# A change to a kernel

A Trainium2 kernel in raw Bass. Each change is traced through the code before it is run; then its result is given, and at the end why.

## The inputs

The reference program's inputs, by name, type and shape:

~~~text
r_bottom_output: float32 [512, 128]
ids: int32 [512, 26]
tbl_0: float32 [125000, 128]
tbl_1: float32 [1000, 128]
tbl_2: float32 [1000, 128]
tbl_3: float32 [12500, 128]
tbl_4: float32 [1000, 128]
tbl_5: float32 [1000, 128]
tbl_6: float32 [12500, 128]
tbl_7: float32 [1250, 128]
tbl_8: float32 [12500, 128]
tbl_9: float32 [12500, 128]
tbl_10: float32 [12500, 128]
tbl_11: float32 [1000, 128]
tbl_12: float32 [1250, 128]
tbl_13: float32 [1000, 128]
tbl_14: float32 [1000, 128]
tbl_15: float32 [12500, 128]
tbl_16: float32 [1000, 128]
tbl_17: float32 [12500, 128]
tbl_18: float32 [1250, 128]
tbl_19: float32 [12500, 128]
tbl_20: float32 [12500, 128]
tbl_21: float32 [1250, 128]
tbl_22: float32 [1000, 128]
tbl_23: float32 [1000, 128]
tbl_24: float32 [1000, 128]
tbl_25: float32 [1000, 128]
W_top1: float32 [479, 512]
b_top1: float32 [512]
W_top2: float32 [512, 256]
b_top2: float32 [256]
W_top3: float32 [256, 1]
~~~

## The kernel

This version passes the check below.

~~~python
import concourse.bass as bass
from concourse import mybir
from contextlib import ExitStack
BATCH, DIM, TABLES = 512, 128, 26
FEATURES = TABLES + 1
SLOTS = 32
TILE = 128
TILES = BATCH // TILE
HID1, HID2 = 512, 256
TURN = 4
STRIPS = 4
STRIP_ITEMS = TILE // STRIPS
BANDS = (FEATURES - 1) // 2
FIRSTS_PER_CHUNK = 9
CHUNKS = FEATURES // FIRSTS_PER_CHUNK
CHUNK_ROWS = FIRSTS_PER_CHUNK * BANDS
BIAS_ROW = CHUNK_ROWS
SMALL = [1, 2, 4, 5, 11, 13, 14, 16, 22, 23, 24, 25]
BIG = [7, 12]
BIG_COUPLES = [2]
PICKED = SMALL[:4] + BIG + SMALL[4:]
PICKS = len(PICKED)
COUPLES = PICKS // 2
GATHERED = [f for f in range(TABLES) if f not in PICKED]
ORDER = PICKED + GATHERED
SMALL_ROWS, BIG_ROWS = 1000, 1250
RPP, BIG_RPP = -(-SMALL_ROWS // 128), -(-BIG_ROWS // 128)
RAWS = 3
WARM_UP = 14
HALF = RPP // 2
FIRST_G = 1 + PICKS
TURNS = [list(range(i, min(i + TURN, FEATURES))) for i in range(FIRST_G, FEATURES, TURN)]
NT = len(TURNS)
def rpp(i):
    return BIG_RPP if i // 2 in BIG_COUPLES else RPP
def places(i):
    half = rpp(i) // 2
    return list(range(half, rpp(i))) + list(range(1, half)) + [0]
def dve_onehots(j):
    return sum((2 if k == 0 else 1) * (rpp(2 * k) - 1) for k in range(j))
def act_onehots(j):
    return sum(2 if k == 0 else 1 for k in range(j))
AFTER_PICK = {2: [(0, 0)], 3: [(0, 1)], 4: [(0, 2)], 6: [(1, 0)], 7: [(1, 1)], 8: [(1, 2)], 10: [(2, 0)], 11: [(2, 1)],
              13: [(2, 2)]}
TAIL_TURNS = [(3, 0), ("z", 0), (3, 1), ("z", 1), (3, 2), ("z", 2), ("z", 3)]
TURN_ORDER = [rows for i in range(PICKS) for rows in AFTER_PICK.get(i, [])] + TAIL_TURNS
PLACE = {what: n for n, what in enumerate(TURN_ORDER)}
BY_ACT = [n < len(TURN_ORDER) - len(TAIL_TURNS) for n in range(len(TURN_ORDER))]
COPIES = [BY_ACT[:n + 1].count(BY_ACT[n]) for n in range(len(TURN_ORDER))]
def dlrm_tower(nc, bottom_turned, ids, picked_ids, picked, tables, w1, w2, b2, w3, out):
    f32, f32r, i32 = mybir.dt.float32, mybir.dt.float32r, mybir.dt.int32
    ALU, ACT = mybir.AluOpType, mybir.ActivationFunctionType
    with ExitStack() as ctx:
        def sb(name, shape, dt=f32):
            return ctx.enter_context(nc.sbuf_tensor(name, shape, dt))
        def ps(name, shape):
            return ctx.enter_context(nc.psum_tensor(name, shape, f32))
        def sem(name):
            return ctx.enter_context(nc.semaphore(name))
        ids_all = sb("ids_all", [128, TILES, TABLES], i32)
        ids_wide = [sb(f"ids_wide{i}", [128, 2, BATCH], i32) for i in range(2)]
        row_int = sb("row_int", [128, RPP + BIG_RPP], i32)
        row_of = sb("row_of", [128, RPP + BIG_RPP])
        minus_row = sb("minus_row", [128, RPP + BIG_RPP])
        distance = sb("distance", [128, 2, BATCH])
        table_raw = [sb(f"table_raw{i}", [128, BIG_RPP, DIM]) for i in range(RAWS)]
        table_hi = [sb(f"table_hi{i}", [128, BIG_RPP, DIM], f32r) for i in range(2)]
        table_lo = [sb(f"table_lo{i}", [128, BIG_RPP, DIM], f32r) for i in range(2)]
        onehot = [sb(f"onehot{i}", [128, RPP, 2, BATCH], f32r) for i in range(2)]
        bottom_t = sb("bottom_t", [128, BATCH])
        rows = [sb(f"rows{i}", [128, FEATURES - FIRST_G, DIM]) for i in range(2)]
        features = sb("features", [128, BATCH // 2, FEATURES, 2])
        grams = sb("grams", [128, FEATURES - 1 + BANDS, SLOTS])
        bands = [sb(f"bands{i}", [128, CHUNKS, CHUNK_ROWS]) for i in range(2)]
        pairs = [sb(f"pairs{i}", [128, CHUNKS, TILE]) for i in range(2)]
        ident = sb("ident", [128, 128])
        with nc.sbuf_tensor("onehot_far", [128, BIG_RPP - RPP, 2, BATCH], f32r) as onehot_far:
            pass
        w1_sb = sb("w1_sb", [128, CHUNKS + 1, HID1])
        w2_sb = sb("w2_sb", [128, HID1 // 128, HID2])
        b2_sb = sb("b2_sb", [128, HID2 // 128])
        w3_sb = sb("w3_sb", [128, HID2 // 128])
        h1 = sb("h1", [128, HID1 // 128, TILE])
        h2 = sb("h2", [128, HID2 // 128, TILE])
        y_sb = distance[0:1, 0, :]
        turn_ps = [ps(f"turn_ps{i}", [128, TURN, TILE]) for i in range(2)]
        prod_ps = [ps(f"prod_ps{i}", [128, STRIP_ITEMS, SLOTS]) for i in range(2)]
        mlp_ps = [ps(f"mlp_ps{i}", [128, 4, TILE]) for i in range(2)]
        pick_ps = mlp_ps
        def first_row(i):
            return RPP if rpp(i) > RPP else 0
        def onehot_of(i, c):
            if c < RPP:
                return onehot[i // 2 % 2][:, c, :, :]
            return onehot_far[:, c - RPP, :, :]
        ids_in = sem("ids_in")
        first_wide_in = sem("first_wide_in")
        wide_in = [sem(f"wide_in{i}") for i in range(2)]
        first_half_in = sem("first_half_in")
        first_hi_ready = sem("first_hi_ready")
        first_lo_ready = sem("first_lo_ready")
        table_in = [sem(f"table_in{i}") for i in range(RAWS)]
        bottom_in = sem("bottom_in")
        w1_in = sem("w1_in")
        mlp_in = sem("mlp_in")
        rows_in = [[sem(f"rows_in{i}_{g}") for g in range(NT)] for i in range(2)]
        ident_zero = sem("ident_zero")
        ident_ready = sem("ident_ready")
        row_int_ready = sem("row_int_ready")
        row_of_ready = sem("row_of_ready")
        minus_row_ready = sem("minus_row_ready")
        distance_ready = sem("distance_ready")
        onehot_act = sem("onehot_act")
        hi_ready = sem("hi_ready")
        lo_ready = sem("lo_ready")
        onehot_ready = sem("onehot_ready")
        picked_done = sem("picked_done")
        picks_ready = sem("picks_ready")
        fills_ready = sem("fills_ready")
        warm_ready = sem("warm_ready")
        bottom_ready = sem("bottom_ready")
        turned = sem("turned")
        turn_dve = sem("turn_dve")
        turn_act = sem("turn_act")
        prods_done = sem("prods_done")
        grams_ready = sem("grams_ready")
        bands_ready = sem("bands_ready")
        h1_done = sem("h1_done")
        h1_ready = sem("h1_ready")
        h2_done = sem("h2_done")
        h2_ready = sem("h2_ready")
        y_done = sem("y_done")
        y_ready = sem("y_ready")
        out_done = sem("out_done")
        block = ctx.enter_context(nc.Block())
        @block.sync
        def _(sp):
            sp.dma_start(ids_all[:], ids).then_inc(ids_in, 16)
            sp.dma_start(table_raw[0][:, HALF:RPP, :], picked[0][:, HALF:RPP, :]).then_inc(first_half_in, 16)
            sp.dma_start(table_raw[0][:, 0:HALF, :], picked[0][:, 0:HALF, :]).then_inc(table_in[0], 16)
            sp.dma_start(ids_wide[0][:, 1, :], picked_ids[0][1].partition_broadcast(128)).then_inc(wide_in[0], 16)
            for i in range(1, PICKS):
                if i % 2 == 1 and i + 1 < PICKS:
                    j = (i + 1) // 2
                    if j >= 2:
                        sp.wait_ge(onehot_ready, dve_onehots(j - 1))
                        sp.wait_ge(distance_ready, act_onehots(j - 1))
                    sp.dma_start(ids_wide[j % 2][:], picked_ids[j].partition_broadcast(128)).then_inc(wide_in[j % 2], 16)
                if i >= RAWS:
                    sp.wait_ge(lo_ready, i - RAWS + 1)
                    sp.wait_ge(hi_ready, i - RAWS + 1)
                sp.dma_start(table_raw[i % RAWS][:, 0:rpp(i), :], picked[i]).then_inc(table_in[i % RAWS], 16)
                if i == 2:
                    sp.dma_start(bottom_t[:], bottom_turned).then_inc(bottom_in, 16)
            sp.wait_ge(picked_done, 2 * BIG_COUPLES[-1] + 2)
            for c in range(CHUNKS + 1):
                sp.dma_start(w1_sb[:, c, :], w1[128 * c:128 * c + 128, :]).then_inc(w1_in, 16)
            sp.dma_start(w2_sb[:], w2.rearrange("(c p) n -> p c n", p=128)).then_inc(mlp_in, 16)
            sp.dma_start(b2_sb[:], b2).then_inc(mlp_in, 16)
            sp.dma_start(w3_sb[:], w3).then_inc(mlp_in, 16)
            sp.wait_ge(y_ready, TILES)
            sp.dma_start(out.rearrange("b n -> n b"), y_sb).then_inc(out_done, 16)
            sp.wait_ge(out_done, 16)
        @block.gpsimd
        def _(pool):
            nc.gpsimd.iota(row_int[:, 0:RPP], pattern=[[1, RPP]], base=0, channel_multiplier=RPP
                           ).then_inc(row_int_ready, 1)
            nc.gpsimd.iota(row_int[:, RPP:], pattern=[[1, BIG_RPP]], base=0, channel_multiplier=BIG_RPP
                           ).then_inc(row_int_ready, 1)
            nc.gpsimd.memset(ident[:], 0.0).then_inc(ident_zero, 1)
            pool.wait_ge(ident_zero, 1)
            nc.gpsimd.affine_select(out=ident[:], in_=ident[:], compare_op=ALU.not_equal, fill=1.0, base=0,
                                    pattern=[[-1, 128]], channel_multiplier=1).then_inc(ident_ready, 1)
            pool.wait_ge(ids_in, 16)
            for t in range(TILES):
                for g, turn in enumerate(TURNS):
                    if t >= 2:
                        pool.wait_ge(turned, PLACE[(t - 2, g)] + 1)
                    for slot in turn:
                        table = ORDER[slot - 1]
                        nc.gpsimd.indirect_dma_start(
                            out=rows[t % 2][:, slot - FIRST_G, :], out_offset=None, in_=tables[table],
                            in_offset=bass.IndirectOffsetOnAxis(ap=ids_all[:, t, table:table + 1], axis=0),
                        ).then_inc(rows_in[t % 2][g], 16)
        def copy_turned(engine_copy, n):
            what, part = TURN_ORDER[n]
            if what == "z":
                return engine_copy(pairs[part % 2][0:CHUNK_ROWS, :, :], turn_ps[n % 2][0:CHUNK_ROWS, 0:CHUNKS, :])
            slots = TURNS[part]
            dst = features[:, bass.ts(what, TILE // 2), slots[0]:slots[-1] + 1, :].rearrange("p b f i -> p f b i")
            return engine_copy(dst, turn_ps[n % 2][:, 0:len(slots), :].rearrange("p f (b i) -> p f b i", i=2))
        @block.vector
        def _(dve):
            def low_half(i, begin, end):
                return nc.vector.tensor_tensor(table_lo[i % 2][:, begin:end, :], table_raw[i % RAWS][:, begin:end, :],
                                               table_hi[i % 2][:, begin:end, :].bitcast(f32), ALU.subtract)
            def pick_operands(i):
                j = i // 2
                if i == 0:
                    dve.wait_ge(first_wide_in, 16)
                elif i == 1 or i % 2 == 0:
                    dve.wait_ge(wide_in[j % 2], 16 * (j // 2 + 1))
                if i % 2 == 0 and j >= 2:
                    dve.wait_ge(picked_done, 2 * (j - 1))
                for c in places(i)[:-1]:
                    row = row_of[:, first_row(i) + c:first_row(i) + c + 1]
                    if j == 0:
                        nc.vector.tensor_scalar(onehot[0][:, c, i, :], ids_wide[0][:, i, :], row,
                                                None, ALU.is_equal).then_inc(onehot_ready, 1)
                    elif i % 2 == 0:
                        nc.vector.tensor_scalar(onehot_of(i, c), ids_wide[j % 2][:], row,
                                                None, ALU.is_equal).then_inc(onehot_ready, 1)
                if i == 0:
                    dve.wait_ge(first_half_in, 16)
                    dve.wait_ge(first_hi_ready, 1)
                    low_half(0, HALF, RPP).then_inc(first_lo_ready, 1)
                dve.wait_ge(table_in[i % RAWS], 16 * (i // RAWS + 1))
                dve.wait_ge(hi_ready, i + 1)
                if i >= 2:
                    dve.wait_ge(picked_done, i - 1)
                low_half(i, 0, HALF if i == 0 else rpp(i)).then_inc(lo_ready, 1)
            def turn_out(n):
                dve.wait_ge(turned, n + 1)
                copy_turned(nc.vector.tensor_copy, n).then_inc(turn_dve, 1)
            def grams_out(t):
                dve.wait_ge(prods_done, t + 1)
                by_second = prod_ps[t % 2][:].rearrange("p m c -> p c m")
                if t >= 1:
                    dve.wait_ge(bands_ready, 2 * t)
                nc.vector.transpose(grams[:, 0:FEATURES - 1, :], by_second[:, 1:FEATURES, :]
                                    ).then_inc(grams_ready, 1)
                nc.vector.transpose(grams[:, FEATURES - 1:, :], by_second[:, 0:BANDS, :]
                                    ).then_inc(grams_ready, 1)
            nc.vector.memset(h1[:, 0, :], 0.0).then_inc(warm_ready, 1)
            dve.wait_ge(row_int_ready, 2)
            nc.vector.tensor_copy(row_of[:], row_int[:]).then_inc(row_of_ready, 1)
            for i in range(2):
                nc.vector.memset(pairs[i][96:128, :, :], 1.0).then_inc(fills_ready, 1)
                nc.vector.memset(prod_ps[i][:], 0.0).then_inc(fills_ready, 1)
            dve.wait_ge(row_of_ready, 1)
            for i in range(PICKS):
                pick_operands(i)
            dve.wait_ge(fills_ready, 4)
            grams_out(0)
            turn_out(PLACE[(3, 0)])
            turn_out(PLACE[("z", 0)])
            grams_out(1)
            turn_out(PLACE[(3, 1)])
            turn_out(PLACE[("z", 1)])
            grams_out(2)
            turn_out(PLACE[(3, 2)])
            turn_out(PLACE[("z", 2)])
            grams_out(3)
            turn_out(PLACE[("z", 3)])
        @block.scalar
        def _(act):
            def table_high(i):
                j = i // 2
                minus = minus_row[:, first_row(i):first_row(i) + 1]
                if i == 0:
                    act.wait_ge(first_wide_in, 16)
                elif i == 1 or i % 2 == 0:
                    act.wait_ge(wide_in[j % 2], 16 * (j // 2 + 1))
                if i % 2 == 0 and j >= 1:
                    act.wait_ge(onehot_act, act_onehots(j))
                if j == 0:
                    nc.scalar.activation(distance[:, i, :], ids_wide[0][:, i, :], ACT.Abs, bias=minus
                                         ).then_inc(distance_ready, 1)
                elif i % 2 == 0:
                    nc.scalar.activation(distance[:], ids_wide[j % 2][:], ACT.Abs, bias=minus
                                         ).then_inc(distance_ready, 1)
                if i == 0:
                    act.wait_ge(first_half_in, 16)
                    nc.scalar.copy(table_hi[0][:, HALF:RPP, :], table_raw[0][:, HALF:RPP, :]
                                   ).then_inc(first_hi_ready, 1)
                act.wait_ge(table_in[i % RAWS], 16 * (i // RAWS + 1))
                if i >= 2:
                    act.wait_ge(picked_done, i - 1)
                end = HALF if i == 0 else rpp(i)
                nc.scalar.copy(table_hi[i % 2][:, 0:end, :], table_raw[i % RAWS][:, 0:end, :]).then_inc(hi_ready, 1)
                if j == 0:
                    act.wait_ge(distance_ready, i + 1)
                    nc.scalar.activation(onehot[0][:, 0, i, :], distance[:, i, :], ACT.Relu, bias=1.0, scale=-4.0
                                         ).then_inc(onehot_act, 1)
                elif i % 2 == 0:
                    act.wait_ge(distance_ready, act_onehots(j + 1))
                    if j >= 2:
                        act.wait_ge(picked_done, 2 * (j - 1))
                    nc.scalar.activation(onehot[j % 2][:, 0, :, :], distance[:], ACT.Relu, bias=1.0, scale=-4.0
                                         ).then_inc(onehot_act, 1)
            def pick_out(i):
                act.wait_ge(picked_done, i + 1)
                nc.scalar.copy(features[:, :, 1 + i, :],
                               pick_ps[i % 2][:].rearrange("p a (b i) -> p (a b) i", i=2)
                               ).then_inc(picks_ready, 1)
            def turn_out(n):
                act.wait_ge(turned, n + 1)
                copy_turned(nc.scalar.copy, n).then_inc(turn_act, 1)
            def bands_out(t):
                gram = grams[:]
                for half, (begin, end) in enumerate(((0, 1), (1, CHUNKS))):
                    act.wait_ge(grams_ready, 2 * t + half + 1)
                    band = bass.AP(gram.tensor, gram.offset + (SLOTS + 1) * FIRSTS_PER_CHUNK * begin,
                                   [gram.ap[0], [SLOTS + 1, FIRSTS_PER_CHUNK * (end - begin)], [SLOTS, BANDS]])
                    nc.scalar.copy(bands[t % 2][:, begin:end, :].rearrange("p q (f d) -> p (q f) d", d=BANDS), band
                                   ).then_inc(bands_ready, 1)
            def h1_out(t, bank):
                act.wait_ge(h1_done, 2 * t + bank + 1)
                nc.scalar.activation(h1[:, 2 * bank:2 * bank + 2, :], mlp_ps[bank][:, 0:2, :], ACT.Relu
                                     ).then_inc(h1_ready, 1)
            def h2_out(t, bank):
                act.wait_ge(h2_done, 2 * t + bank + 1)
                nc.scalar.activation(h2[:, bank, :], mlp_ps[bank][:, 2, :], ACT.Relu, bias=b2_sb[:, bank:bank + 1]
                                     ).then_inc(h2_ready, 1)
            def y_out(t):
                act.wait_ge(y_done, t + 1)
                nc.scalar.copy(y_sb[:, bass.ts(t, TILE)], mlp_ps[0][0:1, 3, :]).then_inc(y_ready, 1)
            act.dma_start(ids_wide[0][:, 0, :], picked_ids[0][0].partition_broadcast(128)).then_inc(first_wide_in, 16)
            act.wait_ge(row_int_ready, 2)
            nc.scalar.activation(minus_row[:], row_int[:], ACT.Copy, scale=-1.0).then_inc(minus_row_ready, 1)
            act.wait_ge(minus_row_ready, 1)
            for i in range(PICKS + 2):
                if i < PICKS:
                    table_high(i)
                if i == 3:
                    act.wait_ge(bottom_in, 16)
                    nc.scalar.copy(features[:, :, 0, :], bottom_t[:].rearrange("p (b i) -> p b i", i=2)).then_inc(bottom_ready, 1)
                for rows_of in AFTER_PICK.get(i - 2, []):
                    turn_out(PLACE[rows_of])
                if 1 <= i <= PICKS:
                    pick_out(i - 1)
            act.wait_ge(fills_ready, 4)
            act.wait_ge(mlp_in, 48)
            act.wait_ge(onehot_act, act_onehots(COUPLES))
            bands_out(0)
            bands_out(1)
            h1_out(0, 0)
            h1_out(0, 1)
            h2_out(0, 0)
            h2_out(0, 1)
            y_out(0)
            bands_out(2)
            h1_out(1, 0)
            h1_out(1, 1)
            h2_out(1, 0)
            h2_out(1, 1)
            y_out(1)
            bands_out(3)
            h1_out(2, 0)
            h1_out(2, 1)
            h2_out(2, 0)
            h2_out(2, 1)
            y_out(2)
            h1_out(3, 0)
            h1_out(3, 1)
            h2_out(3, 0)
            h2_out(3, 1)
            y_out(3)
        @block.tensor
        def _(pe):
            def pick(i):
                if i == 0:
                    pe.wait_ge(first_hi_ready, 1)
                else:
                    pe.wait_ge(hi_ready, i + 1)
                if i >= 2:
                    pe.wait_ge(picks_ready, i - 1)
                acc = pick_ps[i % 2][:].rearrange("p a b -> p (a b)")
                for n, c in enumerate(places(i)):
                    if i == 0 and n == HALF:
                        pe.wait_ge(hi_ready, 1)
                    before = dve_onehots(i // 2) + (RPP - 1 if i == 1 else 0)
                    if c == 0:
                        pe.wait_ge(onehot_act, i + 1 if i < 2 else act_onehots(i // 2 + 1))
                    elif i % 2 == 0 or i == 1:
                        pe.wait_ge(onehot_ready, before + n + 1)
                    nc.tensor.matmul(acc, table_hi[i % 2][:, c, :], onehot_of(i, c)[:, i % 2, :],
                                     start=(n == 0), stop=False)
                if i == 0:
                    pe.wait_ge(first_lo_ready, 1)
                else:
                    pe.wait_ge(lo_ready, i + 1)
                for n, c in enumerate(places(i)):
                    if i == 0 and n == HALF:
                        pe.wait_ge(lo_ready, 1)
                    last = nc.tensor.matmul(acc, table_lo[i % 2][:, c, :], onehot_of(i, c)[:, i % 2, :],
                                            start=False, stop=(n == rpp(i) - 1))
                last.then_inc(picked_done, 1)
            def copied(n):
                pe.wait_ge(turn_act if BY_ACT[n] else turn_dve, COPIES[n])
            def turn_bank_free(n):
                if n >= 2:
                    copied(n - 2)
            def turn(t, g):
                n = PLACE[(t, g)]
                pe.wait_ge(rows_in[t % 2][g], 16 * len(TURNS[g]) * (t // 2 + 1))
                turn_bank_free(n)
                for i, slot in enumerate(TURNS[g]):
                    last = nc.tensor.transpose(turn_ps[n % 2][:, i, :], rows[t % 2][:, slot - FIRST_G, :], ident[:])
                last.then_inc(turned, 1)
            def products(t, half):
                if half == 0:
                    for g in range(NT):
                        copied(PLACE[(t, g)])
                    if t >= 2:
                        pe.wait_ge(grams_ready, 2 * (t - 1))
                for m in range(STRIP_ITEMS // 2 * half, STRIP_ITEMS // 2 * (half + 1)):
                    for s in range(STRIPS):
                        b = TILE * t + STRIP_ITEMS * s + m
                        item = features[:, b // 2, :, b % 2]
                        last = nc.tensor.matmul(prod_ps[t % 2][32 * s:32 * s + FEATURES, m, 0:FEATURES],
                                                item, item, start=True, stop=True)
                if half == 1:
                    last.then_inc(prods_done, 1)
            def pairs_turn(t):
                n = PLACE[("z", t)]
                turn_bank_free(n)
                for q in range(CHUNKS):
                    if q < 2:
                        pe.wait_ge(bands_ready, 2 * t + q + 1)
                    last = nc.tensor.transpose(turn_ps[n % 2][0:CHUNK_ROWS, q, :], bands[t % 2][:, q, :], ident[:])
                last.then_inc(turned, 1)
            def layer1_units(t, n, c, start, stop):
                rhs = bottom_t[:, bass.ts(t, TILE)] if c == CHUNKS else pairs[t % 2][:, c, :]
                return nc.tensor.matmul(mlp_ps[n // 2][:, n % 2, :], w1_sb[:, c, 128 * n:128 * n + 128], rhs,
                                        start=start, stop=stop, skip_group_check=True)
            def layer1(t):
                for n in (2, 3, 0, 1):
                    if n == 0 and t >= 1:
                        pe.wait_ge(y_ready, t)
                    layer1_units(t, n, CHUNKS, n % 2 == 0, False)
                copied(PLACE[("z", t)])
                for n in range(4):
                    for c in range(CHUNKS):
                        last = layer1_units(t, n, c, False, c == CHUNKS - 1)
                    if n % 2 == 1:
                        last.then_inc(h1_done, 1)
            def layer2(t):
                for m in range(2):
                    for c in range(4):
                        if m == 0 and c % 2 == 0:
                            pe.wait_ge(h1_ready, 2 * t + c // 2 + 1)
                        last = nc.tensor.matmul(mlp_ps[m][:, 2, :], w2_sb[:, c, 128 * m:128 * m + 128], h1[:, c, :],
                                                start=(c == 0), stop=(c == 3))
                    last.then_inc(h2_done, 1)
            def layer3(t):
                for m in range(2):
                    pe.wait_ge(h2_ready, 2 * t + m + 1)
                    last = nc.tensor.matmul(mlp_ps[0][0:1, 3, :], w3_sb[:, m:m + 1], h2[:, m, :],
                                            start=(m == 0), stop=(m == 1))
                last.then_inc(y_done, 1)
            pe.wait_ge(warm_ready, 1)
            for _ in range(WARM_UP):
                nc.tensor.matmul(turn_ps[0][:, 0, :], h1[:, 0, :], h1[:, 0, :], start=True, stop=True)
            for i in range(PICKS):
                pick(i)
                for rows_of in AFTER_PICK.get(i, []):
                    if rows_of == (0, 0):
                        pe.wait_ge(ident_ready, 1)
                    turn(*rows_of)
            pe.wait_ge(fills_ready, 4)
            pe.wait_ge(bottom_ready, 1)
            pe.wait_ge(picks_ready, PICKS)
            products(0, 0)
            products(0, 1)
            turn(3, 0)
            products(1, 0)
            pairs_turn(0)
            products(1, 1)
            turn(3, 1)
            pe.wait_ge(w1_in, 16 * (CHUNKS + 1))
            pe.wait_ge(mlp_in, 48)
            layer1(0)
            products(2, 0)
            pairs_turn(1)
            layer2(0)
            layer3(0)
            products(2, 1)
            turn(3, 2)
            layer1(1)
            products(3, 0)
            pairs_turn(2)
            layer2(1)
            layer3(1)
            products(3, 1)
            layer1(2)
            pairs_turn(3)
            layer2(2)
            layer3(2)
            layer1(3)
            layer2(3)
            layer3(3)
_GATHERED = [f"tbl_{f}" for f in GATHERED]
def kernel(**inputs):
    import numpy as _np
    import concourse.bacc as _bacc
    from concourse import mybir as _mybir
    from concourse.bass_utils import run_bass_kernel_spmd as _run
    arrays = {n: _np.ascontiguousarray(inputs[n]) for n in ["W_top2"] + _GATHERED}
    arrays["bottom_turned"] = _np.ascontiguousarray(_np.asarray(inputs["r_bottom_output"]).T)
    for n in ("b_top2", "W_top3"):
        arrays[n] = _np.ascontiguousarray(_np.asarray(inputs[n]).reshape(HID2 // 128, 128).T)
    ids = _np.asarray(inputs["ids"])
    arrays["picked_ids"] = _np.ascontiguousarray(ids[:, PICKED].T).reshape(COUPLES, 2, BATCH)
    small = _np.zeros((len(SMALL), 128 * RPP, DIM), _np.float32)
    for i, f in enumerate(SMALL):
        small[i, :SMALL_ROWS] = _np.asarray(inputs[f"tbl_{f}"])
    arrays["picked_small"] = small.reshape(len(SMALL), 128, RPP, DIM)
    big = _np.zeros((len(BIG), 128 * BIG_RPP, DIM), _np.float32)
    for i, f in enumerate(BIG):
        big[i, :BIG_ROWS] = _np.asarray(inputs[f"tbl_{f}"])
    arrays["picked_big"] = big.reshape(len(BIG), 128, BIG_RPP, DIM)
    arrays["ids"] = _np.ascontiguousarray(ids.reshape(TILES, TILE, TABLES).transpose(1, 0, 2))
    w = _np.asarray(inputs["W_top1"])
    w1 = _np.zeros(((CHUNKS + 1) * 128, HID1), w.dtype)
    pair_row = _np.zeros((FEATURES, FEATURES), _np.int64)
    first, second = _np.triu_indices(FEATURES, k=1)
    pair_row[first, second] = pair_row[second, first] = _np.arange(len(first))
    feature = _np.array([0] + [1 + f for f in ORDER])
    one = _np.repeat(_np.arange(FEATURES), BANDS)
    other = (one + 1 + _np.tile(_np.arange(BANDS), FEATURES)) % FEATURES
    for q in range(CHUNKS):
        part = slice(CHUNK_ROWS * q, CHUNK_ROWS * (q + 1))
        w1[128 * q:128 * q + CHUNK_ROWS] = w[pair_row[feature[one[part]], feature[other[part]]]]
    w1[BIAS_ROW] = _np.asarray(inputs["b_top1"])
    w1[128 * CHUNKS:] = w[len(first):]
    arrays["W_top1"] = w1
    nc = _bacc.Bacc("TRN2", target_bir_lowering=False, num_devices=1)
    ap = {n: nc.dram_tensor(f"in_{n}_dram", a.shape, _mybir.dt.from_np(a.dtype), kind="ExternalInput").ap()
          for n, a in arrays.items()}
    out = nc.dram_tensor("out_0_dram", (BATCH, 1), _mybir.dt.float32, kind="ExternalOutput").ap()
    dlrm_tower(nc, ap["bottom_turned"], ap["ids"], ap["picked_ids"],
               [ap["picked_big"][BIG.index(f)] if f in BIG else ap["picked_small"][SMALL.index(f)] for f in PICKED],
               {f: ap[f"tbl_{f}"] for f in GATHERED}, ap["W_top1"], ap["W_top2"],
               ap["b_top2"], ap["W_top3"], out)
    r = _run(nc, [{f"in_{n}_dram": a for n, a in arrays.items()}], core_ids=[0])
    return r.results[0]["out_0_dram"]
~~~

## The check

Each version is built for the chip and then run in the instruction-level simulator with its race detector on. The run must end, and the outputs must be finite and agree with the reference within bounds. A version can fail by a data race, a semaphore race, a deadlock, NaN or inf, wrong values, a read of memory that it has not written, or a refusal by the build. The simulator fills memory that was never written with NaN and refuses most reads of bytes that still belong to an earlier tile. The race detector takes semaphore waits and drains, with what follows from them, as order. Queue order serves between TensorE's matmuls and transposes, except in the row-tile case below; on another engine it does not order a compute instruction's write after an earlier compute instruction's read, whatever the distance. It also counts as data races, when nothing orders them, two engines on one PSUM bank and 32-partition quadrant, reads included; two matmuls from different row tiles of one tiling mode into one bank and quadrant; and two Pool instructions in which different Q7 cores both read or both write the same 16 partitions, the cores being counted from each operand's start partition. A wait on an engine's compute instruction covers its earlier compute instructions. Most reads of SBUF or PSUM bytes last written under another tensor's name are refused, padding included.

## Change 1, to the kernel above

~~~diff
--- before.py
+++ after.py
@@ -20,28 +20,41 @@
 BIG_COUPLES = [2]
 PICKED = SMALL[:4] + BIG + SMALL[4:]
 PICKS = len(PICKED)
-COUPLES = PICKS // 2
+WHOLE = PICKS - 2
+PARTS = [(i, 0, 2) for i in range(WHOLE)] + [(WHOLE, 0, 1), (WHOLE + 1, 0, 1), (WHOLE, 1, 2), (WHOLE + 1, 1, 2)]
+SIDE = 256
+COUPLES = -(-PICKS // 2)
 GATHERED = [f for f in range(TABLES) if f not in PICKED]
 ORDER = PICKED + GATHERED
 SMALL_ROWS, BIG_ROWS = 1000, 1250
 RPP, BIG_RPP = -(-SMALL_ROWS // 128), -(-BIG_ROWS // 128)
 RAWS = 3
 WARM_UP = 14
+NARROW = (0, 1)
+ACT_SHARE = {}
 HALF = RPP // 2
 FIRST_G = 1 + PICKS
 TURNS = [list(range(i, min(i + TURN, FEATURES))) for i in range(FIRST_G, FEATURES, TURN)]
 NT = len(TURNS)
 def rpp(i):
     return BIG_RPP if i // 2 in BIG_COUPLES else RPP
+def leads(i):
+    return i in NARROW or i % 2 == 0
 def places(i):
     half = rpp(i) // 2
     return list(range(half, rpp(i))) + list(range(1, half)) + [0]
-def dve_onehots(j):
-    return sum((2 if k == 0 else 1) * (rpp(2 * k) - 1) for k in range(j))
-def act_onehots(j):
-    return sum(2 if k == 0 else 1 for k in range(j))
-AFTER_PICK = {2: [(0, 0)], 3: [(0, 1)], 4: [(0, 2)], 6: [(1, 0)], 7: [(1, 1)], 8: [(1, 2)], 10: [(2, 0)], 11: [(2, 1)],
-              13: [(2, 2)]}
+def act_chunks(i):
+    return places(i)[rpp(i) - ACT_SHARE.get(i, 1):]
+def dve_chunks(i):
+    return places(i)[:rpp(i) - ACT_SHARE.get(i, 1)]
+def dve_onehots(i):
+    return sum(len(dve_chunks(k)) for k in range(i) if leads(k))
+def act_onehots(i):
+    return sum(len(act_chunks(k)) for k in range(i) if leads(k))
+def leader(i):
+    return i if leads(i) else i - 1
+AFTER_PICK = {2: [(0, 0)], 3: [(0, 1)], 4: [(0, 2)], 6: [(1, 0)], 7: [(1, 1)], 8: [(1, 2)], 9: [(2, 0)], 10: [(2, 1)],
+              11: [(2, 2)]}
 TAIL_TURNS = [(3, 0), ("z", 0), (3, 1), ("z", 1), (3, 2), ("z", 2), ("z", 3)]
 TURN_ORDER = [rows for i in range(PICKS) for rows in AFTER_PICK.get(i, [])] + TAIL_TURNS
 PLACE = {what: n for n, what in enumerate(TURN_ORDER)}
@@ -89,10 +102,18 @@
         pick_ps = mlp_ps
         def first_row(i):
             return RPP if rpp(i) > RPP else 0
-        def onehot_of(i, c):
+        def compared(i, c):
+            if i in NARROW:
+                return onehot[i // 2 % 2][:, c % RPP, i % 2 + c // RPP, :]
             if c < RPP:
                 return onehot[i // 2 % 2][:, c, :, :]
             return onehot_far[:, c - RPP, :, :]
+        def onehot_of(i, c):
+            return compared(i, c) if i in NARROW else compared(i, c)[:, i % 2, :]
+        def ids_of(i):
+            return ids_wide[i // 2 % 2][:, i % 2, :] if i in NARROW else ids_wide[i // 2 % 2][:]
+        def distance_of(i):
+            return distance[:, i % 2, :] if i in NARROW else distance[:]
         ids_in = sem("ids_in")
         first_wide_in = sem("first_wide_in")
         wide_in = [sem(f"wide_in{i}") for i in range(2)]
@@ -135,17 +156,21 @@
         block = ctx.enter_context(nc.Block())
         @block.sync
         def _(sp):
+            def wide_ids(j):
+                tables_of = min(2, PICKS - 2 * j)
+                sp.dma_start(ids_wide[j % 2][:, 0:tables_of, :], picked_ids[2 * j:2 * j + tables_of].partition_broadcast(128)
+                             ).then_inc(wide_in[j % 2], 16)
             sp.dma_start(ids_all[:], ids).then_inc(ids_in, 16)
             sp.dma_start(table_raw[0][:, HALF:RPP, :], picked[0][:, HALF:RPP, :]).then_inc(first_half_in, 16)
             sp.dma_start(table_raw[0][:, 0:HALF, :], picked[0][:, 0:HALF, :]).then_inc(table_in[0], 16)
-            sp.dma_start(ids_wide[0][:, 1, :], picked_ids[0][1].partition_broadcast(128)).then_inc(wide_in[0], 16)
+            sp.dma_start(ids_wide[0][:, 1, :], picked_ids[1].partition_broadcast(128)).then_inc(wide_in[0], 16)
             for i in range(1, PICKS):
                 if i % 2 == 1 and i + 1 < PICKS:
                     j = (i + 1) // 2
                     if j >= 2:
-                        sp.wait_ge(onehot_ready, dve_onehots(j - 1))
-                        sp.wait_ge(distance_ready, act_onehots(j - 1))
-                    sp.dma_start(ids_wide[j % 2][:], picked_ids[j].partition_broadcast(128)).then_inc(wide_in[j % 2], 16)
+                        sp.wait_ge(onehot_ready, dve_onehots(2 * j - 2))
+                        sp.wait_ge(distance_ready, act_onehots(2 * j - 2))
+                    wide_ids(j)
                 if i >= RAWS:
                     sp.wait_ge(lo_ready, i - RAWS + 1)
                     sp.wait_ge(hi_ready, i - RAWS + 1)
@@ -198,17 +223,13 @@
                 j = i // 2
                 if i == 0:
                     dve.wait_ge(first_wide_in, 16)
-                elif i == 1 or i % 2 == 0:
+                elif leads(i):
                     dve.wait_ge(wide_in[j % 2], 16 * (j // 2 + 1))
                 if i % 2 == 0 and j >= 2:
                     dve.wait_ge(picked_done, 2 * (j - 1))
-                for c in places(i)[:-1]:
-                    row = row_of[:, first_row(i) + c:first_row(i) + c + 1]
-                    if j == 0:
-                        nc.vector.tensor_scalar(onehot[0][:, c, i, :], ids_wide[0][:, i, :], row,
-                                                None, ALU.is_equal).then_inc(onehot_ready, 1)
-                    elif i % 2 == 0:
-                        nc.vector.tensor_scalar(onehot_of(i, c), ids_wide[j % 2][:], row,
+                if leads(i):
+                    for c in dve_chunks(i):
+                        nc.vector.tensor_scalar(compared(i, c), ids_of(i), row_of[:, first_row(i) + c:first_row(i) + c + 1],
                                                 None, ALU.is_equal).then_inc(onehot_ready, 1)
                 if i == 0:
                     dve.wait_ge(first_half_in, 16)
@@ -254,21 +275,25 @@
             turn_out(PLACE[("z", 3)])
         @block.scalar
         def _(act):
+            def ids_distance(i, n):
+                j = i // 2
+                if n == 0:
+                    if i == 0:
+                        act.wait_ge(first_wide_in, 16)
+                    else:
+                        act.wait_ge(wide_in[j % 2], 16 * (j // 2 + 1))
+                if i >= 2 or n >= 1:
+                    act.wait_ge(onehot_act, act_onehots(i) + n)
+                row = first_row(i) + act_chunks(i)[n]
+                nc.scalar.activation(distance_of(i), ids_of(i), ACT.Abs, bias=minus_row[:, row:row + 1]
+                                     ).then_inc(distance_ready, 1)
+            def near_onehots(i, n):
+                act.wait_ge(distance_ready, act_onehots(i) + n + 1)
+                if n == 0 and i >= 4:
+                    act.wait_ge(picked_done, 2 * (i // 2 - 1))
+                nc.scalar.activation(compared(i, act_chunks(i)[n]), distance_of(i), ACT.Relu, bias=1.0, scale=-4.0
+                                     ).then_inc(onehot_act, 1)
             def table_high(i):
-                j = i // 2
-                minus = minus_row[:, first_row(i):first_row(i) + 1]
-                if i == 0:
-                    act.wait_ge(first_wide_in, 16)
-                elif i == 1 or i % 2 == 0:
-                    act.wait_ge(wide_in[j % 2], 16 * (j // 2 + 1))
-                if i % 2 == 0 and j >= 1:
-                    act.wait_ge(onehot_act, act_onehots(j))
-                if j == 0:
-                    nc.scalar.activation(distance[:, i, :], ids_wide[0][:, i, :], ACT.Abs, bias=minus
-                                         ).then_inc(distance_ready, 1)
-                elif i % 2 == 0:
-                    nc.scalar.activation(distance[:], ids_wide[j % 2][:], ACT.Abs, bias=minus
-                                         ).then_inc(distance_ready, 1)
                 if i == 0:
                     act.wait_ge(first_half_in, 16)
                     nc.scalar.copy(table_hi[0][:, HALF:RPP, :], table_raw[0][:, HALF:RPP, :]
@@ -278,20 +303,20 @@
                     act.wait_ge(picked_done, i - 1)
                 end = HALF if i == 0 else rpp(i)
                 nc.scalar.copy(table_hi[i % 2][:, 0:end, :], table_raw[i % RAWS][:, 0:end, :]).then_inc(hi_ready, 1)
-                if j == 0:
-                    act.wait_ge(distance_ready, i + 1)
-                    nc.scalar.activation(onehot[0][:, 0, i, :], distance[:, i, :], ACT.Relu, bias=1.0, scale=-4.0
-                                         ).then_inc(onehot_act, 1)
-                elif i % 2 == 0:
-                    act.wait_ge(distance_ready, act_onehots(j + 1))
-                    if j >= 2:
-                        act.wait_ge(picked_done, 2 * (j - 1))
-                    nc.scalar.activation(onehot[j % 2][:, 0, :, :], distance[:], ACT.Relu, bias=1.0, scale=-4.0
-                                         ).then_inc(onehot_act, 1)
-            def pick_out(i):
-                act.wait_ge(picked_done, i + 1)
-                nc.scalar.copy(features[:, :, 1 + i, :],
-                               pick_ps[i % 2][:].rearrange("p a (b i) -> p (a b) i", i=2)
+            def operands(i):
+                if leads(i):
+                    ids_distance(i, 0)
+                table_high(i)
+                if leads(i):
+                    near_onehots(i, 0)
+                    for n in range(1, len(act_chunks(i))):
+                        ids_distance(i, n)
+                        near_onehots(i, n)
+            def pick_out(part):
+                i, begin, end = PARTS[part]
+                act.wait_ge(picked_done, part + 1)
+                nc.scalar.copy(features[:, SIDE // 2 * begin:SIDE // 2 * end, 1 + i, :],
+                               pick_ps[i % 2][:, 2 * begin:2 * end, :].rearrange("p a (b i) -> p (a b) i", i=2)
                                ).then_inc(picks_ready, 1)
             def turn_out(n):
                 act.wait_ge(turned, n + 1)
@@ -315,24 +340,31 @@
             def y_out(t):
                 act.wait_ge(y_done, t + 1)
                 nc.scalar.copy(y_sb[:, bass.ts(t, TILE)], mlp_ps[0][0:1, 3, :]).then_inc(y_ready, 1)
-            act.dma_start(ids_wide[0][:, 0, :], picked_ids[0][0].partition_broadcast(128)).then_inc(first_wide_in, 16)
+            act.dma_start(ids_wide[0][:, 0, :], picked_ids[0].partition_broadcast(128)).then_inc(first_wide_in, 16)
             act.wait_ge(row_int_ready, 2)
             nc.scalar.activation(minus_row[:], row_int[:], ACT.Copy, scale=-1.0).then_inc(minus_row_ready, 1)
             act.wait_ge(minus_row_ready, 1)
-            for i in range(PICKS + 2):
-                if i < PICKS:
-                    table_high(i)
+            for i in range(WHOLE + 1):
+                operands(i)
                 if i == 3:
                     act.wait_ge(bottom_in, 16)
                     nc.scalar.copy(features[:, :, 0, :], bottom_t[:].rearrange("p (b i) -> p b i", i=2)).then_inc(bottom_ready, 1)
                 for rows_of in AFTER_PICK.get(i - 2, []):
                     turn_out(PLACE[rows_of])
-                if 1 <= i <= PICKS:
+                if 1 <= i < WHOLE:
                     pick_out(i - 1)
+            operands(PICKS - 1)
+            pick_out(WHOLE - 1)
+            for rows_of in AFTER_PICK.get(WHOLE - 1, []):
+                turn_out(PLACE[rows_of])
+            pick_out(WHOLE)
+            pick_out(WHOLE + 1)
+            pick_out(WHOLE + 2)
             act.wait_ge(fills_ready, 4)
             act.wait_ge(mlp_in, 48)
-            act.wait_ge(onehot_act, act_onehots(COUPLES))
+            act.wait_ge(onehot_act, act_onehots(PICKS))
             bands_out(0)
+            pick_out(WHOLE + 3)
             bands_out(1)
             h1_out(0, 0)
             h1_out(0, 1)
@@ -358,33 +390,36 @@
             y_out(3)
         @block.tensor
         def _(pe):
-            def pick(i):
+            def acc(i, begin, end):
+                return pick_ps[i % 2][:, 2 * begin:2 * end, :].rearrange("p a b -> p (a b)")
+            def pick_high(part):
+                i, begin, end = PARTS[part]
                 if i == 0:
                     pe.wait_ge(first_hi_ready, 1)
-                else:
+                elif begin == 0:
                     pe.wait_ge(hi_ready, i + 1)
-                if i >= 2:
-                    pe.wait_ge(picks_ready, i - 1)
-                acc = pick_ps[i % 2][:].rearrange("p a b -> p (a b)")
+                if part >= 2:
+                    pe.wait_ge(picks_ready, part - 1)
                 for n, c in enumerate(places(i)):
                     if i == 0 and n == HALF:
                         pe.wait_ge(hi_ready, 1)
-                    before = dve_onehots(i // 2) + (RPP - 1 if i == 1 else 0)
-                    if c == 0:
-                        pe.wait_ge(onehot_act, i + 1 if i < 2 else act_onehots(i // 2 + 1))
-                    elif i % 2 == 0 or i == 1:
-                        pe.wait_ge(onehot_ready, before + n + 1)
-                    nc.tensor.matmul(acc, table_hi[i % 2][:, c, :], onehot_of(i, c)[:, i % 2, :],
-                                     start=(n == 0), stop=False)
+                    if begin == 0 and leads(i) and c in dve_chunks(i):
+                        pe.wait_ge(onehot_ready, dve_onehots(i) + n + 1)
+                    elif begin == 0 and leads(i):
+                        pe.wait_ge(onehot_act, act_onehots(i) + act_chunks(i).index(c) + 1)
+                    nc.tensor.matmul(acc(i, begin, end), table_hi[i % 2][:, c, :], onehot_of(i, c)[:, SIDE * begin:SIDE * end],
+                                     start=(n == 0), stop=False, skip_group_check=True)
+            def pick_low(part):
+                i, begin, end = PARTS[part]
                 if i == 0:
                     pe.wait_ge(first_lo_ready, 1)
-                else:
+                elif begin == 0:
                     pe.wait_ge(lo_ready, i + 1)
                 for n, c in enumerate(places(i)):
                     if i == 0 and n == HALF:
                         pe.wait_ge(lo_ready, 1)
-                    last = nc.tensor.matmul(acc, table_lo[i % 2][:, c, :], onehot_of(i, c)[:, i % 2, :],
-                                            start=False, stop=(n == rpp(i) - 1))
+                    last = nc.tensor.matmul(acc(i, begin, end), table_lo[i % 2][:, c, :], onehot_of(i, c)[:, SIDE * begin:SIDE * end],
+                                            start=False, stop=(n == rpp(i) - 1), skip_group_check=True)
                 last.then_inc(picked_done, 1)
             def copied(n):
                 pe.wait_ge(turn_act if BY_ACT[n] else turn_dve, COPIES[n])
@@ -452,24 +487,34 @@
             pe.wait_ge(warm_ready, 1)
             for _ in range(WARM_UP):
                 nc.tensor.matmul(turn_ps[0][:, 0, :], h1[:, 0, :], h1[:, 0, :], start=True, stop=True)
-            for i in range(PICKS):
-                pick(i)
+            for i in range(WHOLE):
+                pick_high(i)
+                pick_low(i)
                 for rows_of in AFTER_PICK.get(i, []):
                     if rows_of == (0, 0):
                         pe.wait_ge(ident_ready, 1)
                     turn(*rows_of)
+            pick_high(WHOLE)
+            pick_low(WHOLE)
+            pick_high(WHOLE + 1)
+            pick_low(WHOLE + 1)
+            pick_high(WHOLE + 2)
             pe.wait_ge(fills_ready, 4)
             pe.wait_ge(bottom_ready, 1)
-            pe.wait_ge(picks_ready, PICKS)
+            pe.wait_ge(picks_ready, WHOLE + 2)
             products(0, 0)
+            pick_low(WHOLE + 2)
             products(0, 1)
+            pick_high(WHOLE + 3)
             turn(3, 0)
             products(1, 0)
+            pick_low(WHOLE + 3)
             pairs_turn(0)
             products(1, 1)
             turn(3, 1)
             pe.wait_ge(w1_in, 16 * (CHUNKS + 1))
             pe.wait_ge(mlp_in, 48)
+            pe.wait_ge(picks_ready, WHOLE + 4)
             layer1(0)
             products(2, 0)
             pairs_turn(1)
@@ -501,7 +546,7 @@
     for n in ("b_top2", "W_top3"):
         arrays[n] = _np.ascontiguousarray(_np.asarray(inputs[n]).reshape(HID2 // 128, 128).T)
     ids = _np.asarray(inputs["ids"])
-    arrays["picked_ids"] = _np.ascontiguousarray(ids[:, PICKED].T).reshape(COUPLES, 2, BATCH)
+    arrays["picked_ids"] = _np.ascontiguousarray(ids[:, PICKED].T)
     small = _np.zeros((len(SMALL), 128 * RPP, DIM), _np.float32)
     for i, f in enumerate(SMALL):
         small[i, :SMALL_ROWS] = _np.asarray(inputs[f"tbl_{f}"])
~~~

### Trace

1. Hunks in order.
- Constants: `COUPLES // 2` is replaced by `WHOLE`=12, `PARTS` (16 entries), `SIDE`=256, `NARROW`, an empty `ACT_SHARE`, per-table counting helpers, and `AFTER_PICK` with (2,0),(2,1),(2,2) after picks 9, 10, 11.
- Views: `compared`, `onehot_of`, `ids_of`, `distance_of` over `onehot`, `onehot_far`, `ids_wide`, `distance`.
- SP: `wide_ids(j)`, `picked_ids[1]`, and waits written with table indices.
- Vector: one-hot loop through `leads`, `dve_chunks`.
- Scalar: `ids_distance`, `near_onehots`, `operands`, `pick_out(part)`, and a new order of the final picks.
- PE: `pick_high`, `pick_low` by part on `pick_ps` = `mlp_ps`; the last two parts are interleaved with products; new `picks_ready` waits.
- Host: `picked_ids` is [14, 512] instead of [7, 2, 512].

2. Helper counts. `act_chunks(i)` is `places(i)[rpp-1:]` = [0]; `dve_chunks(i)` is the rest, 7 entries, or 9 for tables 4 and 5. Leaders are 0, 1, 2, 4, ..., 12. `dve_onehots(1)`=7, (2)=14, (4)=21, (6)=30. `act_onehots(2)`=2, (4)=3, (14)=8. In the old code couple 2 began at 21 and couple 3 at 30. The sums agree.

3. Views. For i=1, c=3, `compared` gives `onehot[0][:, 3, 1, :]`, the old address. For i=4, c=9 it gives `onehot_far[:, 1, :, :]`, and `onehot_of` then picks `[:, 0, :]`. A part with (begin, end)=(1,2) slices 256:512 of a 512-wide row. The output `pick_ps[i % 2][:, 2:4, :]` flattens to 256 adjacent columns. The shapes match, within one bank.

4. ID transfers. `picked_ids[0].partition_broadcast(128)` is [128, 512] into `ids_wide[0][:, 0, :]`. At j=6, `tables_of = min(2, 14 - 12)` = 2 and rows 12:14 fill [128, 2, 512]. The reuse wait at j=2 is `onehot_ready` 14 and `distance_ready` 2, which covers couple 0. Increments on `wide_in[0]` are table 1 (16), j=2 (32), j=4 (48), j=6 (64); the reader at i=12 waits 16*(6//2+1)=64. Consistent.

5. Scalar operands. i=0: distance half 0, then the table copy, then a wait for `distance_ready` 1. i=1: the other half, wait for 2. i=2: `onehot_act` 2 before rewriting all of `distance`, then `distance_ready` 3. i=12: `onehot_act` 7 before the write, then `distance_ready` 8 and `picked_done` 10 before writing `onehot[0]`. Tables 8 and 9, the previous users of that buffer, are parts 8 and 9, so 10 covers them. The Scalar engine's own write after its own read is covered by an explicit semaphore each time.

6. `picked_done` now counts parts. Does any wait assume tables beyond 11? The largest operand waits are in `table_high(13)` and `pick_operands(13)`, `picked_done` 12, meaning parts 0..11. Parts equal tables there. SP waits for 6, so the late buffers that reuse `onehot_far` space are written after tables 4 and 5, as before. Closed.

7. Are operands of tables 12 and 13 intact when parts 14 and 15 read them late? `table_hi[0/1]`, `table_lo[0/1]` and `onehot[0]` were last written for 12 and 13, and no later table exists. `y_out` overwrites `distance`, not `onehot`, after `onehot_act` 8. PE took the hi, lo and one-hot waits in parts 12 and 13 ahead of these reads. Skipping them with `begin == 0` is sound.

8. PSUM banks. Part 12 uses `mlp_ps[0]` columns 0:256; part 14 the same bank, columns 256:512, with `start=True`. The Trainium skill's PSUM page says that such a start clears the written-bits of the whole bank, not its data. Part 12 ended in `pick_low(WHOLE)` earlier, so no open sum is hurt. Could PE write bank 0 while Scalar reads part 12? `pick_high(14)` waits for `picks_ready` 13, which includes `pick_out(12)`. `pick_high(15)` waits for 14, including `pick_out(13)` from bank 1. Parts 12 and 13 wait for 11 and 12, covering `pick_out(10)` and `pick_out(11)`. No collision remains.

9. Between `pick_high(14)` and `pick_low(14)` run products into `prod_ps[0]`. Between high and low of part 15 run `turn(3, 0)` and `products(1, 0)`, into `turn_ps[1]` and `prod_ps[1]`. The PSUM allocations are 2 + 4 + 2 banks, all separate, so the bits of the open sums survive. Group interleaving is flagged with `skip_group_check=True`. All these operands start at partition 0 with K=128, so row tiles do not differ.

10. Features. `pick_out(12)` and `(13)` write `features[:, 0:128, 13 or 14, :]`, batch items 0..255. `products(0)` and `products(1)` read b//2 from 0 to 127, after `picks_ready` 14. `pick_out(14)` and `(15)` write 128:256, so they do not touch what those products read. `products(2, 0)` reads from 128; before it stands `pe.wait_ge(picks_ready, WHOLE + 4)` = 16. The same wait frees both banks before `layer1(0)`.

11. A new concurrent pair: Vector `turn_out(PLACE[(3, 0)])` writes `features[:, 192:256, 15:19, :]` while Scalar may write slots 13 and 14 of the same items. The byte ranges interleave but slots 13 and 14 lie below `FIRST_G`=15. No shared byte.

12. Turn order. Scalar copies turns at i=4, 5, 6, 8, 9, 10, 11, 12, and (2,2) after the loop: places 0..8 in order, matching `COPIES` = n+1. PE `turn(2, 0)` has n=6 and needs `turn_act` 5, issued at i=9. `turn(2, 2)` has n=8 and needs 7, issued at i=11. Pool's waits on `turned` on the issuing side use `PLACE` too.

13. Deadlock around the end of the picks. Scalar i=12 needs `picked_done` 11; PE pick 10 needs `picks_ready` 9, from i=10. `operands(13)` needs 12; PE pick 11 needs `picks_ready` 10 and `hi_ready` 12, both from i≤11. `pick_out(11)` and the (2,2) copy follow. `pick_high(13)` needs `hi_ready` 14 and `picks_ready` 12, both supplied by then. Loop i=11 issues `pick_out(10)` and i=12 issues none, so no part is repeated or skipped: 0..10, 11, 12, 13, 14, 15.

14. Deadlock in the tail. `pick_out(14)` waits for `picked_done` 15, from `pick_low(14)` after `products(0, 0)`, which needs only `picks_ready` 14, `fills_ready`, `bottom_ready` and turns already copied. Then `bands_out(0)` waits for `grams_ready` 1 and 2, from `products(0, 1)`. PE continues through `turn(3, 0)` (needs copy 7), `products(1, 0)` and `pick_low(15)`, none needing `bands_out(0)`. `pairs_turn(0)` needs `bands_ready` 2 and the copy of place 8. `pick_out(15)` precedes `bands_out(1)` and needs `picked_done` 16, already on its way. PE's wait for 16 before `layer1(0)` is therefore met. Vector's `grams_out(1)` needs `prods_done` 2, issued before that wait. No cycle.

15. Semaphore races: `picks_ready` and `onehot_act` are incremented by Scalar alone, and `picked_done` by PE alone, each in order. Each wait has one meaning.

16. Nothing found breaks order, values or space; no new buffer is allocated. The riskiest access is the late half of picks 12 and 13: `start=True` in a bank just drained, and `features` written after products have begun. `picks_ready` 13/14 closes the first, and `pe.wait_ge(picks_ready, WHOLE + 4)` before `products(2, 0)` the second. The forecast is a pass.

Verdict before the run: it passes the check (chance of passing: 92 in 100).

### Result

The version passed the check. It also gave the right result on a Trainium2 chip.

## Why change 1 passed

A near version failed with a data race:

~~~text
PsumBankConflict: PSUM bank conflict (core 0): Activation READ(mlp_ps0) and the earlier PE WRITE(mlp_ps0) both use PSUM bank 6, partitions 0-31, and nothing orders them: the earlier instruction is PE instruction #281 and engine Activation is only synchronized with PE instructions through #262.
Prior Instruction I-1053 :  PE Matmult out=[dt.float32@mlp_ps0_set+256:[[512, 128], [1, 256]]] in=[dt.float32r@onehot0_set+6400:[[8192, 128], [1, 256]], dt.float32r@table_hi0_set+768:[[1280, 128], [1, 128]]] start_tensor_calc=False stop_tensor_calc=False tile_size=(128, 128) tile_position=(0, 0) 
[cut]
~~~

From that version to this one:

~~~diff
--- before.py
+++ after.py
@@ -54,6 +54,6 @@
 def leader(i):
     return i if leads(i) else i - 1
-AFTER_PICK = {2: [(0, 0)], 3: [(0, 1)], 4: [(0, 2)], 6: [(1, 0)], 7: [(1, 1)], 8: [(1, 2)], 10: [(2, 0)], 11: [(2, 1)],
-              13: [(2, 2)]}
+AFTER_PICK = {2: [(0, 0)], 3: [(0, 1)], 4: [(0, 2)], 6: [(1, 0)], 7: [(1, 1)], 8: [(1, 2)], 9: [(2, 0)], 10: [(2, 1)],
+              11: [(2, 2)]}
 TAIL_TURNS = [(3, 0), ("z", 0), (3, 1), ("z", 1), (3, 2), ("z", 2), ("z", 3)]
 TURN_ORDER = [rows for i in range(PICKS) for rows in AFTER_PICK.get(i, [])] + TAIL_TURNS
@@ -399,6 +399,6 @@
                 elif begin == 0:
                     pe.wait_ge(hi_ready, i + 1)
-                if i >= 2 and begin == 0:
-                    pe.wait_ge(picks_ready, i - 1)
+                if part >= 2:
+                    pe.wait_ge(picks_ready, part - 1)
                 for n, c in enumerate(places(i)):
                     if i == 0 and n == HALF:
~~~

The easiest place to break is the late half of pick 12. Part 14 is (12, 1, 2), and its matmuls write columns 256:512 of `mlp_ps[0]`, the bank that `pick_out(12)` reads for part 12. The columns are disjoint, but the check's rule, and the Trainium skill's PSUM page, go by bank and 32-partition quadrant.

`if part >= 2: pe.wait_ge(picks_ready, part - 1)` makes part 14 wait for 13, so `pick_out(12)` has finished.

The near version had `if i >= 2 and begin == 0`, which gives part 14 no wait. Its message names a PE write at `mlp_ps0` offset 256 with `onehot0` offset 6400 = 6*1024 + 256. That is chunk 6, the third matmul of part 14. Part 13 has 16 matmuls, and 281 - 16 - 3 = 262, the last instruction of part 12. The Activation read is therefore very likely `pick_out(12)`, which waits for `picked_done` 13.

The other differing hunk moves turn (2, 2) from key 13 to 11. With key 13, the PE loop `for i in range(WHOLE)` would never issue that turn, and `pairs_turn(0)` would wait for ever on `turn_act` 9. This is read from the code, not run.

The trace in hindsight. Step 8 decided it: it took the `picks_ready` waits of parts 12 to 15 and found 13 for part 14, the wait that the near version lacked. Step 13 has one false statement: "PE pick 10 needs picks_ready 9, from i=10". The ninth increment is `pick_out(8)`, which the Scalar loop issues at i=9; the finding of no deadlock is unaffected. Step 1 misquotes the diff: no `COUPLES // 2` is replaced; `COUPLES = PICKS // 2` becomes `COUPLES = -(-PICKS // 2)`, still 7, and nothing rests on it. The simulator pass settles the doubts about deadlock and PSUM conflicts for the check, and the correct chip result agrees with it. The trace did not note that `AFTER_PICK` had to end below `WHOLE`, although step 12 walked the new keys correctly.

To carry over. When an accumulation is split into column parts of one PSUM bank and an earlier part is to be read out before the later one is written, check that the later part's first matmul waits for the read of the earlier part in that bank, counted in parts and not in tables. Check too that a table of follow-up work keyed by loop index has no key beyond the shortened loop.
